# A change to a kernel

A Trainium2 kernel in raw Bass. Each change is traced through the code before it is run; then its result is given, and at the end why.

## The inputs

From the reference program:

~~~python
kernel_name = 'mk_hybrid_d1_jaxref_r8_d1f7bb'
~~~

The reference program's inputs, by name, type and shape:

~~~text
L0_attn_a_x: float32 [32, 256, 128]
L0_attn_a_Wq: float32 [128, 128]
L0_attn_a_bq: float32 [128]
L0_attn_a_Wk: float32 [128, 128]
L0_attn_a_bk: float32 [128]
L0_attn_a_Wv: float32 [64, 128]
L0_attn_a_bv: float32 [64]
L0_attn_a_Wqv: float32 [512, 128]
L0_attn_a_bqv: float32 [512]
L0_attn_a_Ws: float32 [1, 40]
L0_attn_a_bs: float32 [1]
L0_attn_a_Wf: float32 [128, 128]
L0_attn_a_bf: float32 [128]
L0_attn_a_Wr1: float32 [256, 128]
L0_attn_a_br1: float32 [256]
L0_attn_a_Wr2: float32 [128, 256]
L0_attn_a_br2: float32 [128]
L0_attn_a_g1: float32 [128]
L0_attn_a_b1: float32 [128]
L0_attn_a_g2: float32 [128]
L0_attn_a_b2: float32 [128]
L0_attn_b_W_q: float32 [128, 128]
L0_attn_b_W_k: float32 [128, 128]
L0_attn_b_W_v: float32 [128, 128]
L0_attn_b_W_o: float32 [128, 128]
L0_attn_b_beta_param: float32 [16]
L0_ffn_W1: float32 [8, 512, 128]
L0_ffn_b1: float32 [8, 512]
L0_ffn_W2: float32 [8, 128, 512]
L0_ffn_b2: float32 [8, 128]
~~~

## The kernel

This version passes the check below. Parts that the changes do not touch are left out, as marked.

~~~python
import concourse.bass as bass
import concourse.mybir as mybir
from contextlib import ExitStack
F32 = mybir.dt.float32
BF16 = mybir.dt.bfloat16
ALU = mybir.AluOpType
ACT = mybir.ActivationFunctionType
AX = mybir.AxisListType
P = 128
NB, T = 32, 256
NT = T // P
H, HD, R, QK = 16, 8, 8, 32
RD = R * HD
NPART = 3
SROWS = NPART * NPART * HD
MROW = 96
KROWS = MROW + NPART
AROWS = MROW + NPART * H // 2
VC = 96
# ... lines 20 to 22 left out
LAGS = 4
PEELED = 6
def active(j, u, lag, total=NB):
    return not isinstance(j, int) or 0 <= 2 * j + u - lag < total
def pair(j, u, lag):
    return j + (u - lag) // 2, (u - lag) % 2
def pipeline(eng, body, total=NB, stages=LAGS, ahead=0):
    for n in range(-ahead, PEELED):
        body(n // 2, n % 2)
    end = total // 2 - ahead
    with eng.Fori(PEELED // 2, end) as j:
        body(j, 0)
        body(j, 1)
    for n in range(2 * end, total + stages - 1):
        body(n // 2, n % 2)
def apart(eng, spare):
    eng.sem_inc(spare, 1)
def memory(nc, ctx, prefix):
    def sb(name, shape, dt=F32):
        return ctx.enter_context(nc.sbuf_tensor(f"{prefix}_{name}", shape, dt))
    def sem(name):
        return ctx.enter_context(nc.semaphore(f"{prefix}_{name}"))
    return sb, sem
def attention_a(nc, d):
    ctx = ExitStack()
    with ctx:
        def sb(name, shape, dt=F32):
            return ctx.enter_context(nc.sbuf_tensor(name, shape, dt))
        def sem(name):
            return ctx.enter_context(nc.semaphore(name))
        w_q = sb("a_w_q", [P, P])
# ... lines 54 to 59 stand in the diff
        s_v = sb("a_s_v", [RD, R])
        b_qv = sb("a_b_qv", [P, 4, P])
        b_vr = sb("a_b_vr", [RD, P])
        cols = sb("a_cols", [P, 5])
        b_qs = sb("a_b_qs", [P, 1])
        ident = sb("a_ident", [P, P])
        ident16 = sb("a_ident16", [P, P], BF16)
        half = sb("a_half", [P, NT])
# ... lines 68 to 77 left out
        mv = sb("a_mv", [P, NT, 2])
        r1 = sb("a_r1", [P, NT])
        r2 = sb("a_r2", [P, NT])
        rt = sb("a_rt", [P, 4, NT])
        xn = [sb(f"a_xn{i}", [P, T]) for i in range(2)]
        qk = [sb(f"a_qk{i}", [P, 2, T]) for i in range(2)]
        rest = sb("a_rest", [P, 2, T])
        parts = [sb(f"a_parts{i}", [P, 2, NPART, T], BF16) for i in range(2)]
        q_st = [sb(f"a_q_st{i}", [P, H, T], BF16) for i in range(2)]
        k_st = [sb(f"a_k_st{i}", [P, H, T], BF16) for i in range(2)]
        vp = [sb(f"a_vp{i}", [P, NT, VC]) for i in range(2)]
# ... lines 89 to 91 left out
        mt = [sb(f"a_mt{i}", [P, T], BF16) for i in range(2)]
        pick8 = sb("a_pick8", [P, H // 2])
        prob = [sb(f"a_prob{i}", [P, NT, T]) for i in range(4)]
        ov = [sb(f"a_ov{i}", [P, H * NT, RD + R + 1]) for i in range(2)]
# ... lines 96 to 99 left out
        comp3 = sb("a_comp3", [P, H * NT, R])
        cexp = sb("a_cexp", [P, H * NT, R])
        csum = sb("a_csum", [P, H * NT])
# ... lines 103 to 109 stand in the diff
        mt_ps = qk_ps[MROW:AROWS, 0:T // 2].bitcast(BF16)
        spare = sem("a_spare")
# ... lines 112 to 114 left out
        ones_d = sem("a_ones_d")
# ... lines 116 to 124 left out
        folded = sem("a_folded")
        x_in = sem("a_x_in")
# ... lines 127 to 129 left out
        y_d = sem("a_y_d")
        z_d = sem("a_z_d")
        z_t = sem("a_z_t")
        xn_d = sem("a_xn_d")
        qk_p = sem("a_qk_p")
        qk_d = sem("a_qk_d")
        split_d = sem("a_split_d")
        parts_out = sem("a_parts_out")
        stack_in = [[sem(f"a_stack_in{i}{k}") for k in range(2)] for i in range(2)]
        v_p = sem("a_v_p")
        v_d = sem("a_v_d")
# ... lines 141 to 143 left out
        mt_p = sem("a_mt_p")
        mt_d = sem("a_mt_d")
        m_in = [sem(f"a_m_in{i}") for i in range(2)]
        shifted = sem("a_shifted")
        exped = sem("a_exped")
        pv = sem("a_pv")
        ov_d = sem("a_ov_d")
        post = sem("a_post")
        cexp_d = sem("a_cexp_d")
        prod_d = sem("a_prod_d")
        ao_d = sem("a_ao_d")
        y_out = sem("a_y_out")
        ao_out = sem("a_ao_out")
# ... lines 157 to 166 stand in the diff
        @block.sync
        def _(sp):
            def load_weights():
# ... lines 170 to 176 stand in the diff
                                 (s_v[:, :], d["a_sel_v"]),
                                 (b_qv[:, :, :], d["a_bqv_b"].rearrange("(c p) f -> p c f", p=P)),
                                 (b_vr[:, :], d["a_bv_r"])):
                    sp.dma_start(dst, src).then_inc(loaded_v, 16)
# ... lines 181 to 189 left out
            def store_ffn(q):
# ... lines 191 to 193 left out
                for c in range(2):
                    sp.dma_start(d["folded"].rearrange("(q g c) p f -> q c p g f", g=2, c=2)[q, c],
                                 ffn[q % 2][:, :, :]).then_inc(ffn_out, 16)
# ... lines 197 to 212 stand in the diff
                    apart(sp, spare)
                    sp.wait_ge(y_out, n * 16)
                    apart(sp, spare)
                    at = pair(j, u, 0)
                    sp.dma_start(y_dram[at[0], at[1]], y[i][:, :, :]).then_inc(y_out, 16)
# ... lines 218 to 224 left out
                if active(j, u, 0):
# ... lines 226 to 229 left out
                    for half_ in range(2):
                        hs = slice(half_ * H // 2, (half_ + 1) * H // 2)
                        if not isinstance(j, int) or n >= 2:
                            sp.wait_ge(shifted, (n - 2) * H + (half_ + 1) * H // 2)
                            apart(sp, spare)
                        for a in range(NPART):
                            sp.dma_start(q_st[i][a * NPART * HD:(a + 1) * NPART * HD, hs, :],
                                         parts_dram[i, a].rearrange("(d h) t -> d h t", d=HD)[:, hs].unsqueeze(0)
                                         .broadcast_to([NPART, HD, H // 2, T])).then_inc(stack_in[i][half_], 16)
                        sp.dma_start(k_st[i][0:SROWS, hs, :],
# ... lines 240 to 255 stand in the diff
        @block.gpsimd
        def _(pool):
            pool.memset(half[:, :], -0.5).then_inc(half_d, 1)
            pool.wait_ge(half_d, 1)
            pool.wait_ge(loaded, N_LOAD * 16)
            eight = pick8[MROW:AROWS, :]
            one = lambda a: ident[MROW:AROWS, MROW + a * H // 2:MROW + (a + 1) * H // 2]
            pool.tensor_tensor(eight, one(0), one(1), ALU.add).then_inc(pick_d, 1)
# ... lines 264 to 281 stand in the diff
                        pool.wait_ge(parts_out, (n - 1) * 16)
                    def split(k, ins):
                        ins.then_inc(split_d, 1)
                        pool.wait_ge(split_d, n * SPLIT + k)
                        apart(pool, spare)
                    apart(pool, spare)
                    split(1, pool.tensor_scalar(parts[i][:, :, 0, :], qk[i][:, :, :], 1.0, 0.0, ALU.mult, ALU.add))
                    split(2, pool.tensor_tensor(rest[:, :, :], qk[i][:, :, :], parts[i][:, :, 0, :], ALU.subtract))
# ... lines 290 to 313 stand in the diff
                        pool.wait_ge(norm_d, (n + 1) * NORM + k)
                        apart(pool, spare)
                    apart(pool, spare)
                    norm(1, pool.tensor_scalar(rt[:, 0, :], mv[:, :, 1], EPS, None, ALU.add))
                    norm(2, pool.tensor_tensor(r1[:, :], rt[:, 0, :], half[:, :], ALU.pow))
# ... lines 319 to 341 stand in the diff
                act.mul(w_v[:, CQ:CQ + H], bank[0][:, 16:16 + H], QK ** -0.5).then_inc(folded, 1)
# ... lines 343 to 377 stand in the diff
                        act.wait_ge(shifted, b * H + h + 1)
                        if h >= 4 or not isinstance(j, int) or b >= 1:
# ... lines 380 to 400 stand in the diff
            pe.wait_ge(folded, 2)
            def values_weights():
                pe.wait_ge(loaded_v, N_LOAD_V * 16)
                pe.wait_ge(xn_d, 1)
                pe.matmul(bank[0][:, 0:R], w_vn[:, :], s_v[:, :], start=True, stop=True)
                for c in range(4):
                    pe.matmul(bank[0][:, 16:16 + H], w_qv[:, c, :], s_qv[:, c, :], start=c == 0, stop=c == 3)
                pe.matmul(bank[0][:, 32:32 + R], b_vr[:, :], s_v[:, :], start=True, stop=True)
# ... lines 409 to 415 stand in the diff
                    pe.wait_ge(blank, 4)
                pe.wait_ge(ffn_in[q % 2], (q // 2 + 1) * 32)
                for g in range(2):
                    at = 2 * g * P
# ... lines 420 to 426 left out
                    mm = pe.matmul(zv_ps[:, at:at + P], one_row[:, :], b2[:, 2 * q + g, :], start=False, stop=True)
                mm.then_inc(ffn_p, 1)
# ... lines 429 to 474 stand in the diff
                            pe.wait_ge(mp_d, b * MP + 4 * (half_ + 1))
                            pe.wait_ge(qk_d, min(n + 1, NB) * 2 if isinstance(j, int) else (n + 1) * 2)
                            if half_ or not isinstance(j, int) or b >= 1:
                                pe.wait_ge(mt_d, 2 * b + half_)
                            for t in range(NT):
                                mm = pe.transpose(mt_ps[:, t * P:(t + 1) * P],
                                                  mpart[:, t, half_, :, :].rearrange("p a h -> p (a h)"),
# ... lines 482 to 517 stand in the diff
                dve.memset(k_st[i][64:MROW, :, :], 0.0).then_inc(zeros_d, 1)
                dve.memset(q_st[i][64:MROW, :, :], 0.0).then_inc(zeros_d, 1)
            def values_operand():
                dve.memset(w_v[:, RD:VC], 0.0).then_inc(blank, 1)
                dve.memset(b_v[:, RD:VC], 0.0).then_inc(blank, 1)
                dve.wait_ge(blank, 2)
                dve.memset(b_v[:, CS:CS + 1], 1.0).then_inc(blank, 1)
                dve.memset(one_row[:, :], 1.0).then_inc(blank, 1)
            def body(j, u):
# ... lines 527 to 529 left out
                def reduce_unit(w):
                    b = n - 1
                    dve.wait_ge(score, b * H + w + 1)
                    g, t = w // 2, w % 2
                    if w == 0 and later(2):
                        dve.wait_ge(mp_d, b * MP)
                    dve.tensor_reduce(nmax[:, t, 2 * g:2 * g + 2],
                                      s_ps[t][:, :].rearrange("p (h k) -> p h k", h=2), AX.X, ALU.max,
                                      negate=True).then_inc(maxed, 1)
                def split_max(half_, k):
                    b = n - 1
                    hs = slice(half_ * H // 2, (half_ + 1) * H // 2)
                    high, mid, low = (mpart[:, :, half_, c, :] for c in range(NPART))
                    if k:
                        dve.wait_ge(mp_d, b * MP + 4 * half_ + k)
                    else:
                        dve.wait_ge(maxed, b * H + 8 * (half_ + 1))
                        if later(2):
                            dve.wait_ge(mt_p, 2 * (b - 1) + half_ + 1)
                    step = (lambda: dve.tensor_copy(high, nmax[:, :, hs]),
                            lambda: dve.tensor_tensor(nrest[:, :, hs], nmax[:, :, hs], high, ALU.subtract),
                            lambda: dve.tensor_copy(mid, nrest[:, :, hs]),
                            lambda: dve.tensor_tensor(low, nrest[:, :, hs], mid, ALU.subtract))[k]
                    step().then_inc(mp_d, 1)
                def moments(k):
                    t = k % NT
# ... lines 556 to 562 stand in the diff
                    else:
# ... lines 564 to 579 stand in the diff
                    if k or not isinstance(b, int) or b >= 1:
                        dve.wait_ge(post, b * POST + k)
                    if k == 0:
                        dve.wait_ge(ov_d, (b + 1) * H // 2)
# ... lines 584 to 590 stand in the diff
                        lambda: dve.tensor_tensor(comp[:, :, :], ov[o][:, :, CC:CS], wide(inv), ALU.mult),
                        lambda: dve.tensor_tensor(
# ... lines 593 to 599 left out
                        lambda: dve.tensor_tensor(wgt[:, :, :], cexp[:, :, :], wide(cw), ALU.mult))[k]
                    step().then_inc(post, 1)
# ... lines 602 to 649 stand in the diff
        sb, sem = memory(nc, ctx, "b")
        NU, C = NB // 2, 2 * NT
# ... lines 652 to 656 left out
        cols = sb("cols", [P, 4])
        ident = sb("ident", [P, P])
        half = sb("half", [P, C])
        two = lambda name, shape: [sb(f"{name}{i}", shape) for i in range(2)]
        x, y, ao = two("x", [P, C, P]), two("y", [P, C, P]), two("ao", [P, C, P])
# ... lines 662 to 666 left out
        stats, mv = two("stats", [P, C, 6]), two("mv", [P, C, 2])
        var, rs = two("var", [P, C]), two("rs", [P, C])
        bank = [ctx.enter_context(nc.psum_tensor(f"b_bank{i}", [P, 512], F32)) for i in range(8)]
        aot_ps, zt_ps, z1t_ps, r_ps, h_ps, f_ps, g_ps = *bank[0:4], bank[4:6], bank[6], bank[7]
        spare = sem("spare")
# ... lines 672 to 675 left out
        x_in = sem("x_in")
# ... lines 677 to 684 left out
        z_d = [sem(f"z_d{i}") for i in range(2)]
# ... lines 686 to 690 left out
        N_LOAD, N_LATE = 4, 3
        units = lambda a: a.rearrange("b t f -> (b t) f").rearrange("(j u c p) f -> j u p c f", u=2, c=C, p=P)
        x_dram, y_dram, ao_dram, x2_dram = units(d["x"]), units(d["y"]), units(d["ao"]), units(d["x2"])
        wc_dram = d["folded"].rearrange("(j u) p f -> j u p f", u=2)
        has = lambda j, u, lag: active(j, u, lag, NU)
        later = lambda j, n, k: not isinstance(j, int) or n >= k
# ... lines 697 to 754 left out
            def norm(k, n):
                pool.wait_ge(mv_d[k], (n + 1) * C)
                apart(pool, spare)
                pool.tensor_scalar(var[k][:, :], mv[k][:, :, 1], EPS, 1.0, ALU.add, ALU.mult).then_inc(norm_d[k], 1)
                pool.wait_ge(norm_d[k], 2 * n + 1)
                pool.tensor_tensor(rs[k][:, :], var[k][:, :], half[:, :], ALU.pow).then_inc(norm_d[k], 1)
# ... lines 761 to 890 left out
            def normed(k, n, src, dst):
                dve.wait_ge(norm_d[k], 2 * (n + 1))
                for c in range(C):
                    dve.tensor_scalar(dst[:, c, :], src[:, c, :], mv[k][:, c, 0:1], rs[k][:, c:c + 1],
                                      ALU.subtract, ALU.mult).then_inc(z_d[k], 1)
# ... lines 896 to 933 left out
def attention_b(nc, d):
    ctx = ExitStack()
    with ctx:
        sb, sem = memory(nc, ctx, "c")
        SEG = 64
# ... lines 939 to 941 left out
        VP = 2 * 2 * (HD + 1)
        WIN = 96
        VW = VP * (H // 2 - 1) + WIN
        BROWS = SEG + NPART * H // 2
        ST = 8
        S_AT = (1, 2, 4, 5)
        OFF = 7
        two = lambda name, shape, dt=F32: [sb(f"{name}{i}", shape, dt) for i in range(2)]
        w_kq = sb("w_kq", [P, 2, P])
        w_v = sb("w_v", [P, P])
# ... lines 952 to 960 left out
        half = sb("half", [P, NT])
# ... lines 962 to 964 left out
        stats, mv = two("stats", [P, NT, 6]), two("mv", [P, NT, 2])
# ... lines 966 to 969 left out
        q_st, k_st = two("q_st", [P, H, T], BF16), two("k_st", [P, H, T], BF16)
# ... lines 971 to 981 left out
        prob = [sb(f"prob{i}", [P, T]) for i in range(4)]
        dinv, ad = sb("dinv", [P, NT, H]), sb("ad", [P, NT, P])
        at_b = sb("at", [P, T])
        xt, x3, xb, x4 = (two(a, [P, NT, P]) for a in ("xt", "x3_", "xb", "x4_"))
        z4, z4t = sb("z4", [P, NT, P]), sb("z4t", [P, T])
        bank = [ctx.enter_context(nc.psum_tensor(f"c_bank{i}", [P, 512], F32)) for i in range(6)]
        ps_a, ps_b, ps_c, s_ps = *bank[0:3], bank[3:5]
        t_ps = bank[5][:, 0:T]
        o_ps = ctx.enter_context(nc.psum_tensor("c_o_bank", [P, NT, 512], F32))
        mt_ps = ps_a[SEG:BROWS, 0:T // 2].bitcast(BF16)
        spare, loaded, loaded_late = sem("spare"), sem("loaded"), sem("loaded_late")
# ... lines 993 to 995 left out
        x_in, xt_in, wc_in = sem("x_in"), sem("xt_in"), sem("wc_in")
# ... lines 997 to 999 left out
        z_d, zt_p, zt_d = sem("z_d"), sem("zt_p"), sem("zt_d")
# ... lines 1001 to 1003 left out
        stack_in = [[sem(f"stack_in{i}{k}") for k in range(2)] for i in range(2)]
        vs_p = sem("vs_p")
        vs_d = sem("vs_d")
        v_d = sem("v_d")
# ... lines 1008 to 1015 left out
        mt_p, mt_d = sem("mt_p"), sem("mt_d")
        shifted, exped, pv = sem("shifted"), sem("exped"), sem("pv")
# ... lines 1018 to 1033 left out
        later = lambda j, b, k: not isinstance(j, int) or b >= k
        pairs = lambda a: a.rearrange("(j u) (i p) f -> j u p i f", u=2, p=P)
        x_dram, out_dram, wc_dram = pairs(d["x2"]), pairs(d["out"]), d["folded"]
        parts_dram = d["c_parts_dram"]
        flat = lambda a: a[:, :, :].rearrange("p c f -> p (c f)")
        N_LOAD, N_LATE, SPLIT, MP, AD, VD = 3, 4, 4, 8, 6, 4
        MT_AT = (3, 7)
# ... lines 1041 to 1134 left out
            def norm(k, b):
                pool.wait_ge(mv_d[k], (b + 1) * NT)
                apart(pool, spare)
                pool.tensor_scalar(var[k][:, :], mv[k][:, :, 1], EPS, 1.0, ALU.add, ALU.mult).then_inc(norm_d[k], 1)
                pool.wait_ge(norm_d[k], 2 * b + 1)
                pool.tensor_tensor(rs[k][:, :], var[k][:, :], half[:, :], ALU.pow).then_inc(norm_d[k], 1)
# ... lines 1141 to 1453 left out
            def normed(k, b, src, dst, done):
                dve.wait_ge(norm_d[k], 2 * (b + 1))
                for t in range(NT):
                    dve.tensor_scalar(dst[:, t, :], src[:, t, :], mv[k][:, t, 0:1], rs[k][:, t:t + 1],
                                      ALU.subtract, ALU.mult).then_inc(done, 1)
# ... lines 1459 to 1461 left out
                def split_max(h2, k):
                    b = n - 1
                    hs = slice(h2 * H // 2, (h2 + 1) * H // 2)
                    high, mid, low = (mpart[:, :, h2, c, :] for c in range(NPART))
                    if k:
                        dve.wait_ge(mp_d, b * MP + 4 * h2 + k)
                    else:
                        dve.wait_ge(maxed, b * ST + 4 * (h2 + 1))
                        if later(j, b, 1):
                            dve.wait_ge(mt_p, 2 * (b - 1) + h2 + 1)
                    step = (lambda: dve.tensor_copy(high, nmax[:, :, hs]),
                            lambda: dve.tensor_tensor(nrest[:, :, hs], nmax[:, :, hs], high, ALU.subtract),
                            lambda: dve.tensor_copy(mid, nrest[:, :, hs]),
                            lambda: dve.tensor_tensor(low, nrest[:, :, hs], mid, ALU.subtract))[k]
                    step().then_inc(mp_d, 1)
                def reduce_unit(q, t):
                    b = n - 1
                    w = 2 * q + t
                    dve.wait_ge(score, b * ST + w + 1)
                    if w == 0 and later(j, b, 1):
                        dve.wait_ge(mp_d, b * MP)
                    dve.tensor_reduce(nmax[:, t, 4 * q:4 * q + 4],
                                      s_ps[t][:, :].rearrange("p (h k) -> p h k", h=4), AX.X, ALU.max,
                                      negate=True).then_inc(maxed, 1)
# ... lines 1486 to 1667 left out
~~~

## The check

Each version is built for the chip and then run in the instruction-level simulator with its race detector on. The run must end, and the outputs must be finite and agree with the reference within bounds. A version can fail by a data race, a semaphore race, a deadlock, NaN or inf, wrong values, a read of memory that it has not written, or a refusal by the build. The simulator fills memory that was never written with NaN and refuses most reads of bytes that still belong to an earlier tile. The race detector takes semaphore waits and drains, with what follows from them, as order. Queue order serves between TensorE's matmuls and transposes, except in the row-tile case below; on another engine it does not order a compute instruction's write after an earlier compute instruction's read, whatever the distance. It also counts as data races, when nothing orders them, two engines on one PSUM bank and 32-partition quadrant, reads included; two matmuls from different row tiles of one tiling mode into one bank and quadrant; and two Pool instructions in which different Q7 cores both read or both write the same 16 partitions, the cores being counted from each operand's start partition. A wait on an engine's compute instruction covers its earlier compute instructions. Most reads of SBUF or PSUM bytes last written under another tensor's name are refused, padding included.

## Change 1, to the kernel above

~~~diff
--- before.py
+++ after.py
@@ -54,6 +54,7 @@
         w_k = sb("a_w_k", [P, P])
         w_v = sb("a_w_v", [P, VC])
         b_v = sb("a_b_v", [P, VC])
+        vb_raw = sb("a_vb_raw", [P, 2, RD])
         w_qv = sb("a_w_qv", [P, 4, P])
         w_vn = sb("a_w_vn", [RD, P])
         s_qv = sb("a_s_qv", [P, 4, H])
@@ -103,7 +104,7 @@
         cinv = sb("a_cinv", [P, H * NT])
         cw = sb("a_cw", [P, H * NT])
         wgt = sb("a_wgt", [P, H * NT, R])
-        prod = sb("a_prod", [P, H * NT, RD])
+        prod = [sb(f"a_prod{i}", [P, H * NT, RD]) for i in range(2)]
         ao = [sb(f"a_ao{i}", [P, NT, P]) for i in range(2)]
         bank = [ctx.enter_context(nc.psum_tensor(f"a_bank{i}", [P, 512], F32)) for i in range(8)]
         zv_ps, qk_ps, s_ps, t_ps, o_ps = bank[0], bank[1], bank[2:4], bank[4:6], bank[6:8]
@@ -157,10 +158,11 @@
         parts_dram = d["a_parts_dram"]
         pairs = lambda a: a.rearrange("(j u) (i p) f -> j u p i f", u=2, p=P)
         x_dram, y_dram, ao_dram = pairs(d["x"]), pairs(d["y"]), pairs(d["ao"])
-        SPLIT, NORM, MP, POST = 4, 7, 8, 9
-        OFF = 11
-        S_AT = (1, 2, 3, 4, 6, 7, 8, 9)
-        MT_AT = (6, 11)
+        SPLIT, NORM, MP, POST = 4, 6, 8, 9
+        OFF, PVLAG = 13, 2
+        S_AT = (0, 0, 1, 2, 2, 3, 4, 5, 6, 7, 8, 9, 10, 11, 12, 13)
+        MT_AT = (9, 15)
+        PIECES, STAGES, FOLDED = 4, 5, 8
         N_LOAD, N_LOAD_V = 4, 8
         FOLD_AT = range(1, 1 + NG // 2)
         block = ctx.enter_context(nc.Block())
@@ -170,7 +172,7 @@
                 for dst, src in ((ident[:, :], d["ident"]), (cols[:, :], d["a_cols"]),
                                  (w_q[:, :], d["a_Wq"]), (w_k[:, :], d["a_Wk"])):
                     sp.dma_start(dst, src).then_inc(loaded, 16)
-                for dst, src in ((w_v[:, 0:RD], d["a_Wv_t"]), (b_v[:, 0:RD], d["a_bv_b"]),
+                for dst, src in ((vb_raw[:, 0, :], d["a_Wv_t"]), (vb_raw[:, 1, :], d["a_bv_b"]),
                                  (w_qv[:, :, :], d["a_Wqv"].rearrange("(c p) f -> p c f", p=P)),
                                  (w_vn[:, :], d["a_Wv"]),
                                  (s_qv[:, :, :], d["a_sel_qv"].rearrange("(c p) f -> p c f", p=P)),
@@ -197,16 +199,16 @@
             def body(j, u):
                 n = 2 * j + u
                 i = u
-                if active(j, u, -1):
-                    if not isinstance(j, int) or n >= 1:
-                        sp.wait_ge(z_d, n * NT)
+                if active(j, u, -2):
+                    if not isinstance(j, int) or n >= 0:
+                        sp.wait_ge(y_d, (n + 1) * NT)
                         apart(sp, spare)
-                    if not isinstance(j, int) or n >= 0:
-                        sp.wait_ge(x_in, (n + 1) * 16)
+                    if not isinstance(j, int) or n >= -1:
+                        sp.wait_ge(x_in, (n + 2) * 16)
                         apart(sp, spare)
-                    at = pair(j, u, -1)
-                    sp.dma_start(x[1 - i][:, :, :], x_dram[at[0], at[1]]).then_inc(x_in, 16)
-                if isinstance(j, int) and n == -1:
+                    at = pair(j, u, -2)
+                    sp.dma_start(x[i][:, :, :], x_dram[at[0], at[1]]).then_inc(x_in, 16)
+                if isinstance(j, int) and n == -2:
                     load_weights()
                 if active(j, u, 0):
                     sp.wait_ge(y_d, (n + 1) * NT)
@@ -240,16 +242,16 @@
                                      parts_dram[i, NPART:2 * NPART].rearrange("c (d h) t -> (c d) h t", d=HD)[:, hs]
                                      .unsqueeze(0).broadcast_to([NPART, NPART * HD, H // 2, T])
                                      ).then_inc(stack_in[i][half_], 16)
-                if active(j, u, 3):
-                    at = pair(j, u, 3)
-                    sp.wait_ge(ao_d, (n - 2) * NT)
+                if active(j, u, 4):
+                    at = pair(j, u, 4)
+                    sp.wait_ge(ao_d, (n - 3) * NT)
                     apart(sp, spare)
-                    sp.wait_ge(ao_out, (n - 3) * 16)
+                    sp.wait_ge(ao_out, (n - 4) * 16)
                     apart(sp, spare)
-                    sp.dma_start(ao_dram[at[0], at[1]], ao[1 - i][:, :, :]).then_inc(ao_out, 16)
+                    sp.dma_start(ao_dram[at[0], at[1]], ao[i][:, :, :]).then_inc(ao_out, 16)
                 if isinstance(j, int) and n in FOLD_AT:
                     store_ffn(n - 1)
-            pipeline(sp, body, ahead=1)
+            pipeline(sp, body, stages=STAGES, ahead=2)
             sp.wait_ge(y_out, NB * 16)
             sp.wait_ge(ao_out, NB * 16)
             sp.wait_ge(ffn_out, NG * 16)
@@ -264,18 +266,21 @@
             pool.wait_ge(pick_d, 1)
             pool.tensor_tensor(eight, eight, one(2), ALU.add).then_inc(pick_d, 1)
             pool.wait_ge(pick_d, 2)
+            def spread(half_, b, o):
+                pool.wait_ge(mt_d, 2 * b + half_ + 1)
+                if not isinstance(b, int) or b >= 2:
+                    pool.wait_ge(shifted, (b - 2) * H + (half_ + 1) * H // 2)
+                apart(pool, spare)
+                hs = slice(half_ * H // 2, (half_ + 1) * H // 2)
+                pool.tensor_scalar(q_st[o][MROW:AROWS, hs, :],
+                                   mt[half_][MROW:AROWS, :].unsqueeze(1).broadcast_to([AROWS - MROW, H // 2, T]),
+                                   1.0, 0.0, ALU.mult, ALU.add).then_inc(m_in[half_], 1)
+                pool.wait_ge(m_in[half_], b + 1)
             def body(j, u):
                 n = 2 * j + u
                 i = u
-                if active(j, u, 3):
-                    b, o = n - 3, 1 - i
-                    pool.wait_ge(post, (b + 1) * POST)
-                    if not isinstance(j, int) or n >= 4:
-                        pool.wait_ge(ao_d, b * NT)
-                    pool.tensor_tensor(
-                        prod[:, :, :].rearrange("p g (r e) -> p g r e", r=R),
-                        ov[o][:, :, 0:RD].rearrange("p g (r e) -> p g r e", r=R),
-                        wgt[:, :, :].unsqueeze(3).broadcast_to([P, H * NT, R, HD]), ALU.mult).then_inc(prod_d, 1)
+                if active(j, u, 2):
+                    spread(1, n - 2, i)
                 if active(j, u, 0):
                     pool.wait_ge(qk_d, (n + 1) * 2)
                     if not isinstance(j, int) or n >= 2:
@@ -290,24 +295,10 @@
                     split(3, pool.tensor_scalar(parts[i][:, :, 1, :], rest[:, :, :], 1.0, 0.0, ALU.mult, ALU.add))
                     split(4, pool.tensor_tensor(parts[i][:, :, 2, :], rest[:, :, :], parts[i][:, :, 1, :],
                                                 ALU.subtract))
-                def spread(half_):
-                    b, o = n - 1, 1 - i
-                    pool.wait_ge(mt_d, 2 * b + half_ + 1)
-                    if not isinstance(j, int) or b >= 2:
-                        pool.wait_ge(shifted, (b - 2) * H + (half_ + 1) * H // 2)
-                    apart(pool, spare)
-                    hs = slice(half_ * H // 2, (half_ + 1) * H // 2)
-                    pool.tensor_scalar(q_st[o][MROW:AROWS, hs, :],
-                                       mt[half_][MROW:AROWS, :].unsqueeze(1).broadcast_to([AROWS - MROW, H // 2, T]),
-                                       1.0, 0.0, ALU.mult, ALU.add).then_inc(m_in[half_], 1)
-                    pool.wait_ge(m_in[half_], b + 1)
-                if active(j, u, 1):
-                    if active(j, u, 3):
-                        pool.wait_ge(prod_d, n - 2)
-                    spread(0)
                 if active(j, u, -1):
                     pool.wait_ge(mv_d, (n + 2) * NT)
                     if not isinstance(j, int) or n >= 0:
+                        pool.wait_ge(y_d, (n + 1) * NT)
                         pool.wait_ge(z_d, (n + 1) * NT)
                     def norm(k, ins):
                         ins.then_inc(norm_d, 1)
@@ -319,23 +310,39 @@
                     norm(3, pool.tensor_tensor(rt[:, 1, :], r1[:, :], r1[:, :], ALU.mult))
                     norm(4, pool.tensor_tensor(rt[:, 2, :], rt[:, 1, :], mv[:, :, 1], ALU.mult))
                     norm(5, pool.tensor_scalar(rt[:, 3, :], rt[:, 2, :], EPS, None, ALU.add))
-                    norm(6, pool.tensor_tensor(rt[:, 1, :], rt[:, 3, :], half[:, :], ALU.pow))
-                    norm(7, pool.tensor_tensor(r2[:, :], rt[:, 1, :], r1[:, :], ALU.mult))
+                    norm(6, pool.tensor_tensor(r2[:, :], rt[:, 3, :], half[:, :], ALU.pow))
                 if active(j, u, 1):
-                    spread(1)
+                    spread(0, n - 1, 1 - i)
+                if active(j, u, 3):
+                    b, o = n - 3, 1 - i
+                    pool.wait_ge(post, (b + 1) * POST)
+                    if not isinstance(j, int) or n >= 5:
+                        pool.wait_ge(ao_d, (b - 1) * NT)
+                    apart(pool, spare)
+                    for k in range(PIECES):
+                        gs = slice(k * H * NT // PIECES, (k + 1) * H * NT // PIECES)
+                        pool.tensor_tensor(
+                            prod[o][:, gs, :].rearrange("p g (e r) -> p g e r", r=R),
+                            ov[o][:, gs, 0:RD].rearrange("p g (e r) -> p g e r", r=R),
+                            wgt[:, gs, :].unsqueeze(2).broadcast_to([P, H * NT // PIECES, HD, R]), ALU.mult
+                            ).then_inc(prod_d, 1)
+                        pool.wait_ge(prod_d, b * PIECES + k + 1)
+                        apart(pool, spare)
                 if isinstance(j, int) and 0 <= n < 2:
                     for half_ in range(2):
                         pool.tensor_scalar(k_st[i][MROW:AROWS, half_ * H // 2:(half_ + 1) * H // 2, :],
                                            eight.unsqueeze(2).broadcast_to([AROWS - MROW, H // 2, T]),
                                            1.0, 0.0, ALU.mult, ALU.add).then_inc(ones_d, 1)
                         pool.wait_ge(ones_d, 2 * n + half_ + 1)
-            pipeline(pool, body, ahead=1)
+            pipeline(pool, body, stages=STAGES, ahead=1)
         @block.scalar
         def _(act):
             act.wait_ge(loaded, N_LOAD * 16)
             act.mul(b_qs[:, :], cols[:, 0:1], HD ** -0.5).then_inc(folded, 1)
             act.copy(ident16[:, :], ident[:, :]).then_inc(folded, 1)
             def values_weights():
+                by_e = lambda a: a.rearrange("p (e r) -> p r e", r=R)
+                by_r = lambda a: a.rearrange("p (r e) -> p r e", r=R)
                 act.wait_ge(fold_p, 1)
                 act.wait_ge(blank, 3)
                 act.copy(w_v[:, CC:CS], bank[0][:, 0:R]).then_inc(folded, 1)
@@ -343,35 +350,42 @@
                 act.copy(b_v[:, CC:CS], bank[0][:, 32:32 + R]).then_inc(folded, 1)
                 act.activation(b_v[:, CQ:CQ + H], bank[0][:, 48:48 + H], ACT.Identity, scale=QK ** -0.5,
                                bias=cols[:, 4:5]).then_inc(folded, 1)
+                act.copy(by_e(w_v[:, 0:RD]), by_r(vb_raw[:, 0, :])).then_inc(folded, 1)
+                act.copy(by_e(b_v[:, 0:RD]), by_r(vb_raw[:, 1, :])).then_inc(folded, 1)
             def body(j, u):
                 n = 2 * j + u
                 i = u
                 for s in range(H):
-                    if s == 2 and active(j, u, 0):
-                        act.wait_ge(z_t, n + 1)
-                        act.activation(xn[i][:, :], zv_ps[:, 0:T], ACT.Identity, scale=cols[:, 2:3],
-                                       bias=cols[:, 3:4]).then_inc(xn_d, 1)
-                    if s == 4 and active(j, u, 0):
-                        act.wait_ge(qk_p, n + 1)
-                        act.activation(qk[i][:, 0, :], qk_ps[:, 0:T], ACT.Identity, scale=HD ** -0.5,
-                                       bias=b_qs[:, 0:1]).then_inc(qk_d, 1)
-                        act.activation(qk[i][:, 1, :], qk_ps[:, T:2 * T], ACT.Identity,
-                                       bias=cols[:, 1:2]).then_inc(qk_d, 1)
                     if s == 0 and isinstance(j, int) and n in FOLD_AT:
                         act.wait_ge(ffn_p, n)
                         if n > 2:
                             act.wait_ge(ffn_out, (n - 2) * 32)
                         act.copy(ffn[(n - 1) % 2][:, :, :].rearrange("p g f -> p (g f)"), zv_ps[:, :]
                                  ).then_inc(ffn_d, 1)
+                    if s == 0 and active(j, u, 2):
+                        b = n - 2
+                        act.wait_ge(mt_p, 2 * (b + 1))
+                        if not isinstance(j, int) or b >= 1:
+                            act.wait_ge(m_in[1], b)
+                        act.copy(mt[1][MROW:AROWS, :], mt_ps).then_inc(mt_d, 1)
+                    if s == 1 and active(j, u, 0):
+                        act.wait_ge(z_t, n + 1)
+                        act.activation(xn[i][:, :], zv_ps[:, 0:T], ACT.Identity, scale=cols[:, 2:3],
+                                       bias=cols[:, 3:4]).then_inc(xn_d, 1)
+                    if s == 3 and active(j, u, 0):
+                        act.wait_ge(qk_p, n + 1)
+                        act.activation(qk[i][:, 0, :], qk_ps[:, 0:T], ACT.Identity, scale=HD ** -0.5,
+                                       bias=b_qs[:, 0:1]).then_inc(qk_d, 1)
+                        act.activation(qk[i][:, 1, :], qk_ps[:, T:2 * T], ACT.Identity,
+                                       bias=cols[:, 1:2]).then_inc(qk_d, 1)
                     if s == 9 and isinstance(j, int) and n == 0:
                         values_weights()
-                    for half_ in range(2):
-                        if s == MT_AT[half_] and active(j, u, 1):
-                            b = n - 1
-                            act.wait_ge(mt_p, 2 * b + half_ + 1)
-                            if not isinstance(j, int) or b >= 1:
-                                act.wait_ge(m_in[half_], b)
-                            act.copy(mt[half_][MROW:AROWS, :], mt_ps).then_inc(mt_d, 1)
+                    if s == 10 and active(j, u, 1):
+                        b = n - 1
+                        act.wait_ge(mt_p, 2 * b + 1)
+                        if not isinstance(j, int) or b >= 1:
+                            act.wait_ge(m_in[0], b)
+                        act.copy(mt[0][MROW:AROWS, :], mt_ps).then_inc(mt_d, 1)
                     lag, h = (1, s - OFF) if s >= OFF else (2, s + H - OFF)
                     b = n - lag
                     if active(j, u, lag):
@@ -380,21 +394,27 @@
                             act.wait_ge(pv, b * H + h - 3)
                         act.activation(prob[h % 4][:, :, :].rearrange("p a b -> p (a b)"), t_ps[h % 2][:, :],
                                        ACT.Exp).then_inc(exped, 1)
-                    lag, g = (lag, h // 2 - 1) if h >= 2 else (lag + 1, H // 2 - 1)
+                    lag, g = (lag, h // 2 - 2) if h >= 4 else (lag + 1, h // 2 + H // 2 - 2)
                     b = n - lag
                     if h % 2 == 0 and active(j, u, lag):
                         act.wait_ge(pv, b * H + 2 * g + 2)
                         if g == 0 and (not isinstance(j, int) or b >= 2):
-                            act.wait_ge(prod_d, b - 1)
+                            act.wait_ge(prod_d, (b - 1) * PIECES)
                         act.copy(ov[(i + lag) % 2][:, 4 * g:4 * g + 4, :],
                                  o_ps[g % 2][:, 0:4 * VC].rearrange("p (g c) -> p g c", g=4)[:, :, 0:CQ]
                                  ).then_inc(ov_d, 1)
-                    if s == 15 and active(j, u, 2):
-                        act.wait_ge(post, (n - 2) * POST + 5)
-                        if not isinstance(j, int) or n >= 3:
-                            act.wait_ge(post, (n - 2) * POST)
+                    if s == 5 and active(j, u, 3):
+                        b = n - 3
+                        act.wait_ge(post, b * POST + 5)
                         act.activation(cexp[:, :, :], comp3[:, :, :], ACT.Exp).then_inc(cexp_d, 1)
-            pipeline(act, body, ahead=1)
+                    if s >= H - NT and active(j, u, -1):
+                        t = s - H + NT
+                        act.wait_ge(y_d, (n + 1) * NT + t + 1)
+                        if not isinstance(j, int) or n >= 1:
+                            act.wait_ge(z_t, n)
+                        act.activation(z[1 - i][:, t, :], y[1 - i][:, t, :], ACT.Copy, scale=r2[:, t:t + 1]
+                                       ).then_inc(z_d, 1)
+            pipeline(act, body, stages=STAGES, ahead=1)
         @block.tensor
         def _(pe):
             pe.wait_ge(loaded, N_LOAD * 16)
@@ -409,7 +429,7 @@
                 for c in range(4):
                     mm = pe.matmul(bank[0][:, 48:48 + H], b_qv[:, c, :], s_qv[:, c, :], start=c == 0, stop=c == 3)
                 mm.then_inc(fold_p, 1)
-                pe.wait_ge(folded, 6)
+                pe.wait_ge(folded, FOLDED)
             def fold(q):
                 if q == 0:
                     pe.wait_ge(ffn_b_in, 32)
@@ -429,46 +449,72 @@
             def body(j, u):
                 n = 2 * j + u
                 i = u
-                def score_unit(s, t):
-                    if s in S_AT and active(j, u, 1):
-                        b, o, g = n - 1, 1 - i, S_AT.index(s)
-                        if g % (H // 4) == 0 and t == 0:
-                            pe.wait_ge(stack_in[o][g // (H // 4)], (pair(j, u, 1)[0] + 1) * 4 * 16)
-                        w = 2 * g + t
+                def score_half(w, hh):
+                    b, o, g, t = n - 1, 1 - i, w // 2, w % 2
+                    if hh == 0:
+                        if w % H == 0 or w % H == H // 2:
+                            pe.wait_ge(stack_in[o][w // (H // 2)], (pair(j, u, 1)[0] + 1) * 4 * 16)
                         if w >= 2 or not isinstance(j, int) or b >= 1:
                             pe.wait_ge(maxed, b * H + w - 1)
-                        for hh in range(2):
-                            mm = pe.matmul(s_ps[t][:, hh * T:(hh + 1) * T],
-                                           q_st[o][0:MROW, 2 * g + hh, t * P:(t + 1) * P],
-                                           k_st[o][0:MROW, 2 * g + hh, :], start=True, stop=True)
+                    mm = pe.matmul(s_ps[t][:, hh * T:(hh + 1) * T],
+                                   q_st[o][0:MROW, 2 * g + hh, t * P:(t + 1) * P],
+                                   k_st[o][0:MROW, 2 * g + hh, :], start=True, stop=True)
+                    if hh:
                         mm.then_inc(score, 1)
+                def shift(b, h, o, c):
+                    if c == 0:
+                        if isinstance(b, int) and b < 2 and h == 0:
+                            pe.wait_ge(ones_d, 2 * (b + 1))
+                        if h % (H // 2) == 0:
+                            pe.wait_ge(m_in[h // (H // 2)], b + 1)
+                        if h >= 2 or not isinstance(j, int) or b >= 1:
+                            pe.wait_ge(exped, b * H + h - 1)
+                    mm = pe.matmul(t_ps[h % 2][:, c * T:(c + 1) * T],
+                                   k_st[o][0:AROWS, h, c * P:(c + 1) * P], q_st[o][0:AROWS, h, :],
+                                   start=True, stop=True)
+                    if c:
+                        mm.then_inc(shifted, 1)
+                def values(b, h, o, k):
+                    g, t, c = h // 2, k // NT, k % NT
+                    if k == 0:
+                        pe.wait_ge(exped, b * H + h + 1)
+                        if h == 0:
+                            pe.wait_ge(v_d, b + 1)
+                        if h % 2 == 0 and (g >= 2 or not isinstance(j, int) or b >= 1):
+                            pe.wait_ge(ov_d, b * (H // 2) + g - 1)
+                    at = (2 * (h % 2) + t) * VC
+                    mm = pe.matmul(o_ps[g % 2][:, at:at + VC], prob[h % 4][:, c, t * P:(t + 1) * P],
+                                   vp[o][:, c, :], start=c == 0, stop=c == NT - 1)
+                    if k == 3:
+                        mm.then_inc(pv, 1)
                 for s in range(H):
                     if s == 0 and isinstance(j, int) and n in FOLD_AT:
-                        pe.wait_ge(v_d, n)
+                        if n > 1:
+                            pe.wait_ge(v_d, n - 1)
                         fold(n - 1)
                     if s == 9 and isinstance(j, int) and n == 0:
                         values_weights()
-                    if s == 1 and active(j, u, 0):
+                    if s == 0 and active(j, u, 0):
                         if isinstance(j, int) and n in FOLD_AT:
                             pe.wait_ge(ffn_d, n)
                         pe.wait_ge(z_d, (n + 1) * NT)
-                        if not isinstance(j, int) or n >= 1:
-                            pe.wait_ge(v_d, n)
+                        if not isinstance(j, int) or n >= 2:
+                            pe.wait_ge(v_d, n - 1)
                         for t in range(NT):
                             mm = pe.transpose(zv_ps[:, t * P:(t + 1) * P], z[i][:, t, :], ident[:, :])
                         mm.then_inc(z_t, 1)
-                    if s == 3 and active(j, u, 0):
+                    if s == 2 and active(j, u, 0):
                         pe.wait_ge(xn_d, n + 1)
                         if not isinstance(j, int) or n >= 2:
                             pe.wait_ge(mt_d, 2 * (n - 1))
                         pe.matmul(qk_ps[:, 0:T], w_q[:, :], xn[i][:, :], start=True, stop=True)
                         pe.matmul(qk_ps[:, T:2 * T], w_k[:, :], xn[i][:, :], start=True, stop=True).then_inc(qk_p, 1)
-                    if s == 10 and active(j, u, 0):
+                    if s == 4 and active(j, u, 1):
+                        pe.wait_ge(xn_d, min(n + 1, NB) if isinstance(j, int) else n + 1)
                         for t in range(NT):
-                            mm = pe.matmul(zv_ps[:, t * VC:(t + 1) * VC], xn[i][:, t * P:(t + 1) * P], w_v[:, :],
+                            mm = pe.matmul(zv_ps[:, t * VC:(t + 1) * VC], xn[1 - i][:, t * P:(t + 1) * P], w_v[:, :],
                                            start=True, stop=True)
                         mm.then_inc(v_p, 1)
-                    score_unit(s, 0)
                     for half_ in range(2):
                         if s == MT_AT[half_] and active(j, u, 1):
                             b = n - 1
@@ -482,36 +528,18 @@
                                                   ident16[:, :])
                             mm.then_inc(mt_p, 1)
                     lag, h = (1, s - OFF) if s >= OFF else (2, s + H - OFF)
-                    if active(j, u, lag):
-                        b, o = n - lag, (i + lag) % 2
-                        if isinstance(b, int) and b < 2 and h == 0:
-                            pe.wait_ge(ones_d, 2 * (b + 1))
-                        if h % (H // 2) == 0:
-                            pe.wait_ge(m_in[h // (H // 2)], b + 1)
-                        if h >= 2 or not isinstance(j, int) or b >= 1:
-                            pe.wait_ge(exped, b * H + h - 1)
-                        for c in range(NT):
-                            mm = pe.matmul(t_ps[h % 2][:, c * T:(c + 1) * T],
-                                           k_st[o][0:AROWS, h, c * P:(c + 1) * P], q_st[o][0:AROWS, h, :],
-                                           start=True, stop=True)
-                        mm.then_inc(shifted, 1)
-                    score_unit(s, 1)
-                    lag, h = (lag, h - 1) if h else (lag + 1, H - 1)
-                    if active(j, u, lag):
-                        b, o = n - lag, (i + lag) % 2
-                        g = h // 2
-                        pe.wait_ge(exped, b * H + h + 1)
-                        if h == 0:
-                            pe.wait_ge(v_d, b + 1)
-                        if h % 2 == 0 and (g >= 2 or not isinstance(j, int) or b >= 1):
-                            pe.wait_ge(ov_d, b * (H // 2) + g - 1)
-                        for t in range(NT):
-                            for c in range(NT):
-                                at = (2 * (h % 2) + t) * VC
-                                mm = pe.matmul(o_ps[g % 2][:, at:at + VC], prob[h % 4][:, c, t * P:(t + 1) * P],
-                                               vp[o][:, c, :], start=c == 0, stop=c == NT - 1)
-                        mm.then_inc(pv, 1)
-            pipeline(pe, body, ahead=1)
+                    plag, ph = (lag, h - PVLAG) if h >= PVLAG else (lag + 1, h + H - PVLAG)
+                    units = [w for w in range(H) if S_AT[w] == s] if active(j, u, 1) else []
+                    halves = [(w, hh) for w in units for hh in range(2)]
+                    for k in range(4):
+                        if k < NT and active(j, u, lag):
+                            shift(n - lag, h, (i + lag) % 2, k)
+                        if k >= 2:
+                            for w, hh in halves[(k - 2) * len(units):(k - 1) * len(units)]:
+                                score_half(w, hh)
+                        if active(j, u, plag):
+                            values(n - plag, ph, (i + plag) % 2, k)
+            pipeline(pe, body, stages=STAGES, ahead=1)
         @block.vector
         def _(dve):
             def stack_zeros(i):
@@ -556,7 +584,7 @@
                     if k == 0:
                         dve.wait_ge(x_in, (n + 2) * 16)
                         if later(0):
-                            dve.wait_ge(z_d, (n + 1) * NT)
+                            dve.wait_ge(y_d, (n + 1) * NT)
                             dve.wait_ge(norm_d, (n + 1) * NORM)
                     if k < NT:
                         dve.bn_stats(stats[:, t, :], x[1 - i][:, t, :]).then_inc(stats_d, 1)
@@ -564,16 +592,34 @@
                         dve.wait_ge(stats_d, (n + 1) * NT + t + 1)
                         apart(dve, spare)
                         dve.bn_aggr(mv[:, t, :], stats[:, t, :]).then_inc(mv_d, 1)
-                def normed(k):
-                    t = k % NT
-                    if k == 0:
+                def normed(t):
+                    if t == 0:
                         dve.wait_ge(norm_d, (n + 2) * NORM)
                         if later(1):
                             dve.wait_ge(y_out, n * 16)
-                            dve.wait_ge(z_t, n)
-                    dst, scale, done = ((y, r1, y_d), (z, r2, z_d))[k // NT]
-                    dve.tensor_scalar(dst[1 - i][:, t, :], x[1 - i][:, t, :], mv[:, t, 0:1], scale[:, t:t + 1],
-                                      ALU.subtract, ALU.mult).then_inc(done, 1)
+                            dve.wait_ge(z_d, n * NT)
+                    dve.tensor_scalar(y[1 - i][:, t, :], x[1 - i][:, t, :], mv[:, t, 0:1], r1[:, t:t + 1],
+                                      ALU.subtract, ALU.mult).then_inc(y_d, 1)
+                def summed(t):
+                    b, o = n - 4, i
+                    if t == 0:
+                        dve.wait_ge(prod_d, (b + 1) * PIECES)
+                        if later(6):
+                            dve.wait_ge(ao_out, (b - 1) * 16)
+                    dve.tensor_reduce(
+                        ao[o][:, t, :].rearrange("p (h e) -> p h e", h=H),
+                        prod[o][:, :, :].rearrange("p (h i) (e r) -> p i h e r", i=NT, r=R)[:, t],
+                        AX.X, ALU.add).then_inc(ao_d, 1)
+                def new_values():
+                    b, o = n - 1, 1 - i
+                    if isinstance(j, int) and n == 1:
+                        dve.wait_ge(folded, FOLDED)
+                    dve.wait_ge(v_p, b + 1)
+                    if later(3):
+                        dve.wait_ge(pv, (b - 1) * H)
+                        dve.wait_ge(post, (b - 2) * POST + 3)
+                    dve.tensor_tensor(vp[o][:, :, :], zv_ps[:, 0:NT * VC].rearrange("p (i c) -> p i c", i=NT),
+                                      b_v[:, :].unsqueeze(1).broadcast_to([P, NT, VC]), ALU.add).then_inc(v_d, 1)
                 def weigh(k, b, o):
                     def wide(a):
                         return a[:, :].unsqueeze(2).broadcast_to([P, H * NT, R])
@@ -584,7 +630,7 @@
                     if k == 5:
                         dve.wait_ge(cexp_d, b + 1)
                     if k == 8 and (not isinstance(b, int) or b >= 1):
-                        dve.wait_ge(prod_d, b)
+                        dve.wait_ge(prod_d, b * PIECES)
                     by_head = lambda a: a[:, :, :].rearrange("p (h i) r -> p h i r", i=NT)
                     step = (
                         lambda: dve.reciprocal(inv[:, :], ov[o][:, :, CS]),
@@ -602,48 +648,50 @@
                 if isinstance(j, int) and n == 0:
                     stack_zeros(0)
                     values_operand()
-                if active(j, u, 3):
-                    for k in range(5, POST):
-                        weigh(k, n - 3, 1 - i)
-                if active(j, u, 1):
-                    for w in range(H // 2):
-                        reduce_unit(w)
-                    for k in range(MP // 2):
-                        split_max(0, k)
-                    for w in range(H // 2, H):
-                        reduce_unit(w)
+                def reduces(lo, hi):
+                    if active(j, u, 1):
+                        for w in range(lo, hi):
+                            reduce_unit(w)
+                def weighs(lo, hi):
+                    if active(j, u, 3):
+                        for k in range(lo, hi):
+                            weigh(k, n - 3, 1 - i)
+                def splits(half_):
+                    if active(j, u, 1):
+                        for k in range(MP // 2):
+                            split_max(half_, k)
+                reduces(0, 1)
+                weighs(0, 2)
+                reduces(1, 2)
+                weighs(2, 4)
+                reduces(2, 3)
+                weighs(4, 5)
                 for k in range(MP // 2):
-                    if active(j, u, 1):
-                        split_max(1, k)
+                    if k % 2 == 0:
+                        reduces(3 + k // 2, 4 + k // 2)
                     if active(j, u, -1):
                         moments(k)
-                if active(j, u, 3):
-                    b, o = n - 3, 1 - i
-                    dve.wait_ge(prod_d, b + 1)
-                    if later(5):
-                        dve.wait_ge(ao_out, (b - 1) * 16)
+                reduces(5, H // 2)
+                splits(0)
+                reduces(8, 9)
+                weighs(5, 7)
+                reduces(9, 10)
+                weighs(7, POST)
+                for t in range(NT):
+                    reduces(10 + t, 11 + t)
+                    if active(j, u, 4):
+                        summed(t)
+                if active(j, u, 1):
+                    new_values()
+                reduces(12, 14)
+                if active(j, u, -1):
                     for t in range(NT):
-                        dve.tensor_reduce(
-                            ao[o][:, t, :].rearrange("p (h e) -> p h e", h=H),
-                            prod[:, :, :].rearrange("p (h i) (r e) -> p i h e r", i=NT, r=R)[:, t],
-                            AX.X, ALU.add).then_inc(ao_d, 1)
-                for k in range(5):
-                    if active(j, u, 2):
-                        weigh(k, n - 2, i)
-                    if k < 2 * NT and active(j, u, -1):
-                        normed(k)
-                if active(j, u, 0):
-                    if isinstance(j, int) and n == 0:
-                        dve.wait_ge(folded, 6)
-                    dve.wait_ge(v_p, n + 1)
-                    if later(2):
-                        dve.wait_ge(pv, (n - 1) * H)
-                        dve.wait_ge(post, (n - 2) * POST + 3)
-                    dve.tensor_tensor(vp[i][:, :, :], zv_ps[:, 0:NT * VC].rearrange("p (i c) -> p i c", i=NT),
-                                      b_v[:, :].unsqueeze(1).broadcast_to([P, NT, VC]), ALU.add).then_inc(v_d, 1)
+                        normed(t)
+                reduces(14, H)
+                splits(1)
                 if isinstance(j, int) and n == 0:
                     stack_zeros(1)
-            pipeline(dve, body, ahead=1)
+            pipeline(dve, body, stages=STAGES, ahead=1)
 def dense(nc, d):
     ctx = ExitStack()
     with ctx:
~~~

### Trace

1. The hunks in order.
 - `vb_raw` [P,2,RD] is new; `a_Wv_t` and `a_bv_b` load into it.
 - `prod` becomes two buffers.
 - Constants: NORM 7→6, OFF 11→13, PVLAG 2, a 16-entry `S_AT`, `MT_AT` (9,15), PIECES 4, STAGES 5, FOLDED 8.
 - SP: x is prefetched two items ahead into `x[i]`; the `ao` store moves to lag 4; ahead=2.
 - Pool: `spread(1)` moves to lag 2, the norm has six steps, and the product comes in four pieces with (e r) columns.
 - ScalarE: two permuting copies, half-1 `mt` copy at lag 2, `ov` copies shifted, `cexp` at lag 3, z computed from y.
 - PE: `score_half`, `shift` and `values` interleaved; value matmul at lag 1, s=4.
 - VectorE: `normed` makes y only; `summed` at lag 4; `new_values` at lag 1; weigh 0-4 at lag 3; new interleaving.

2. Weights. Are `w_v[:,0:RD]` and `b_v[:,0:RD]` written before use? The load list still holds eight DMAs, equal to N_LOAD_V. PE waits `loaded_v`, then raises `fold_p`; ScalarE waits `fold_p` 1 before `act.copy(by_e(w_v...), by_r(vb_raw...))`. Increments of `folded` are 2+4+2=8=FOLDED. PE waits 8 at n=0, s=9, before the first value matmul at n=1, and VectorE waits 8 at n==1. Closed.

3. Permutation. Column (e r) of `w_v` takes raw (r e), so `vp` and `ov` hold (e r). The product broadcasts `wgt` with `unsqueeze(2)` over e, and `summed` reduces r after `(e r)`. Row index in `ov` is 4g+2(h%2)+t = 2h+t, matching `(h i)`. Four pieces of eight groups cover 32. The values agree.

4. x prefetch. n=-2: j=-1,u=0, `pair(-1,0,-2)`=(0,0) into x[0], no wait. n=-1: (0,1) into x[1] after `x_in` 16. n=0: `y_d` 2, `x_in` 32, item 2 into x[0]. Could z still read x? It now reads `y`. Each load starts only when all earlier increments have arrived, so VectorE's `(n+2)*16` is met by one set only. Middle loop: n=6..27, then ints 28..35; item n+2 stays below 32. Closed.

5. y, r1, r2, z. y[1-i] is rewritten after `y_out` n*16 and `z_d` n*NT, items through n-1, the buffer's former item. Pool rewrites r1 and r2 after `y_d` and `z_d` (n+1)*NT. ScalarE waits `y_d` (n+1)*NT+t+1; VectorE raised it after `norm_d` (n+2)*NORM, so r2 is ordered. z[1-i] is rewritten after `z_t` n. Step 6 of the norm writes r2=(r1²var+EPS)^-0.5, and z=y*r2 equals the former z up to rounding. A per-partition scale is a legal ACTIVATE operand in the Trainium skill on ScalarE.

6. Bank 0. n=1: `fold(0)` follows `folded` 8; the transpose waits `ffn_d` 1; the value matmul at s=4 waits `xn_d` 2. n=2: fold and transpose wait `v_d` 1. Last, n=32: no transpose runs, so what separates the item-31 matmul from VectorE reading item 30? `values(30,0)` at body 31, s=15 waits `v_d` 31. That closes the tail.

7. Bank 1. `mt` half 0 is transposed at s=9 after `qk_d`; half 1 at s=15 after `mt_d` 2b+1. ScalarE copies it at the next s=0; the q/k matmul at s=2 waits `mt_d` 2(n-1), exactly both halves of item n-2. For n=1 no such wait runs, but `xn_d` 2 follows ScalarE's earlier `qk` reads of item 0, and a wait on an engine's compute instruction covers its earlier compute instructions. `qk[i]` reuse at n=2 sits behind `mt_p` 2, which descends from scores, stacks and split of item 0.

8. Banks 2-7. Score w=0 waits `maxed` b*H-1, the reduction of w=14 of the former item in the same `s_ps`; w=1 waits b*H. With two units at one s, k=2 emits unit one whole and k=3 unit two; with one, its halves. Shift h waits `exped` b*H+h-1. `values` g waits `ov_d` b*8+g-1, i.e. copy g-2; t=0 ends its chain before t=1 starts, so no open accumulation is cleared. At s=13 the copy is g=6 of item n-2, at s=15 g=7, at s=1 g=0: no copy omitted.

9. `ov`, `prod`, `wgt`. `ov` g=0 of item b waits `prod_d` (b-1)*4, items through b-2. Pool's `prod[o]` waits `ao_d` (b-1)*NT, items through b-2. `wgt` waits b*4. `cexp` waits post b*POST+5, above the removed b*POST. `ao` waits `ao_out` (b-1)*16 from b=2. All close.

10. Pool neighbours. Do different-core accesses overlap now that spreads from partition 96 stand beside full-width operations? Each spread ends in `wait_ge(m_in[half_], b + 1)`, each norm, split and piece in its own counter's wait. Every new neighbour is separated.

11. Can the new interleaving lock? Middle body n: PE s=3 (w=5) needs maxed 4, reduction 3, placed before `moments(0)`. s=8 (w=10) needs reduction 8, after `splits(0)`. s=9 (w=11) needs reduction 9, after weigh 5, hence `cexp` at ScalarE s=5, which needs only PE s≤5 and weigh 4. s=12 (w=14) needs reduction 12, after `new_values`, whose matmul ran at s=4. s=13 needs `m_in[0]`: PE s=9, ScalarE s=10, then Pool after norm, whose `mv_d` VectorE gave earlier and `z_d` belongs to body n-1. s=15 needs split half 1, after `normed`; ScalarE's z at s=14 comes after the same `normed`. SP's half-1 stack of item n waits for shift 15 of item n-2 at s=12, and its first score comes in body n+1, s=6. No arrow returns.

12. Ends. STAGES 5 runs to n=35, where `summed` and SP's store take item 31. n=-1 gives only stats, norm, y and z.

13. Space: growth is 8 KiB plus 512 B per partition, small. Lines 226-229 and 384-387-like parts left out are set aside here.

14. Forecast: no fault stands. The riskiest new access is the value matmul into bank 0 at lag 1; its tail case closes by `pe.wait_ge(v_d, b + 1)` in `values`. A pass is expected, with residual doubt about long wait chains.

Verdict before the run: it passes the check (chance of passing: 85 in 100).

### Result

The version passed the check. It also gave the right result on a Trainium2 chip.

## Why change 1 passed

A near version deadlocked:

~~~text
DeadlockException: Deadlock detected!
simulate(): machine quiescent with 30 timeline(s) still parked — deadlock:
  core 0 I-1323: parked on SemWait { wait: SyncWait { sync_type: semaphore, id: 120, ant_name: Some("a_y_d"), wait_mode: sem_ge_imm, wait_value: Some(1), wait_reg: None }, receive_overhead_ns: 8 }
  core 0 I-2312: parked on SemWait { wait: SyncWait { sync_type: semaphore, id: 121, ant_name: Some("a_z_d"), wait_mode: sem_ge_imm, wait_value: Some(2), wait_reg: None }, receive_overhead_ns: 29 }
[cut]
~~~

From that version to this one:

~~~diff
--- before.py
+++ after.py
@@ -159,5 +159,5 @@
         pairs = lambda a: a.rearrange("(j u) (i p) f -> j u p i f", u=2, p=P)
         x_dram, y_dram, ao_dram = pairs(d["x"]), pairs(d["y"]), pairs(d["ao"])
-        SPLIT, NORM, MP, POST = 4, 7, 8, 9
+        SPLIT, NORM, MP, POST = 4, 6, 8, 9
         OFF, PVLAG = 13, 2
         S_AT = (0, 0, 1, 2, 2, 3, 4, 5, 6, 7, 8, 9, 10, 11, 12, 13)
~~~

The change cuts the norm chain to six increments of `norm_d`: the old seventh is gone, and `norm(6, ...)` now writes `r2` directly. The easiest break is the constant that turns items into counts. `SPLIT, NORM, MP, POST = 4, 6, 8, 9` keeps it right: at n = -1 VectorE's `dve.wait_ge(norm_d, (n + 2) * NORM)` asks for 6, which the six steps give.

The near version differs only in `NORM` 7. Pool's own waits `(n + 1) * NORM + k` at n = -1 ask for 1 to 6 and pass. VectorE then asks for 7, while `norm_d` stands at 6. Pool's next norm is behind `pool.wait_ge(y_d, (n + 1) * NT)`, and only VectorE, stuck there, raises `y_d`. The message fits: the `a_y_d` wait at 1 is likely ScalarE's `act.wait_ge(y_d, (n + 1) * NT + t + 1)` at n = -1, t = 0, and the `a_z_d` wait at 2 is likely PE's `pe.wait_ge(z_d, (n + 1) * NT)` at n = 0. The message does not name the engines, and the cut part is not shown.

The rule, from the code: for a `wait_ge` to mean that an item's whole chain is done, its per-item factor must equal the increments per item. The version itself also gave the right result on the chip; no run of the near version on a chip is shown.

The trace in hindsight. The most telling lines were steps 1 and 5, which set the six-step norm beside `NORM` 7→6 and followed `norm_d` into y and z. They did not count the six increments against the first wait of 6, the exact point the near version breaks.

False: step 12, "n=-1 gives only stats, norm, y and z": SP also loads item 1 at n = -1, as step 4 says. Step 13, "384-387-like parts left out": lines 380 to 400 stand in the diff.

The pass settles, for the simulator, step 14's doubt about long wait chains; the correct chip result is separate evidence. Step 13 set the left-out lines 226-229 aside unseen.

To carry over. When a change adds or removes a step in a chain that raises a counting semaphore, count the increments per item and compare them with the constant that every wait multiplies, starting at the first trip.
